# A change to a kernel

A Trainium2 kernel in Tile. Each change is traced through the code before it is run; then its result is given, and at the end why.

## The inputs

From the reference program:

~~~python
kernel_name = 'mk_conv_attn_hybrid_d2_conv_nhwc128_221a8e'
~~~

The reference program's inputs, by name, type and shape:

~~~text
x: float32 [4, 48, 48, 128]
L0_conv_in_proj_w: float32 [512, 128]
L0_conv_conv_w: float32 [256, 1, 3, 3]
L0_conv_conv_b: float32 [256]
L0_conv_x_proj_w: float32 [4, 40, 256]
L0_conv_dt_proj_w: float32 [4, 256, 8]
L0_conv_dt_proj_b: float32 [4, 256]
L0_conv_A_logs: float32 [1024, 16]
L0_conv_Ds: float32 [1024]
L0_conv_norm_g: float32 [256]
L0_conv_norm_b: float32 [256]
L0_conv_out_proj_w: float32 [128, 256]
L1_ffn_sigma: float32 [16]
L1_ffn_phi: float32 [4096, 16]
L1_ffn_M_u: float32 [4, 3, 128, 128]
L1_ffn_M_phi_plus: float32 [4, 16, 128, 128]
L1_ffn_M_phi_minus: float32 [4, 16, 128, 128]
L1_ffn_log_weights: float32 [4]
L1_ffn_gumbel: float32 [4]
~~~

## The kernel

This version passes the check below. Parts that the changes do not touch are left out, as marked.

~~~python
from contextlib import ExitStack
import concourse.bass as bass
import concourse.tile as tile
from concourse import mybir
from concourse.masks import make_identity
from concourse._compat import with_exitstack
F32 = mybir.dt.float32
AF = mybir.ActivationFunctionType
ALU = mybir.AluOpType
AX = mybir.AxisListType
PSUM = bass.MemoryType.PSUM
DRAM = bass.MemoryType.DRAM
P = 128
B, H, W, C = 4, 48, 48, 128
L = H * W
NJ = L // 256
D, NS, R, K = 256, 16, 8, 4
NH = D // P
CS = 384
SUB = 384
NT = L // P
G4, DL, C4, Q4 = 4, 32, 4, 4
# ... lines 23 to 31 stand in the diff
        self.es = ExitStack()
        for p, (bufs, space) in pools.items():
            setattr(self, p, self.es.enter_context(
                tc.tile_pool(name=f"{name}_{p}", bufs=bufs, side=side, space=space, reuse_waits="tile")))
    def close(self):
        self.es.close()
@with_exitstack
def hybrid_kernel(ctx: ExitStack, tc: tile.TileContext, a: dict, out: bass.AP):
    nc = tc.nc
    ctx.enter_context(tc.manual_schedule())
    wp = ctx.enter_context(tc.tile_pool(name="w", bufs=1, side="left"))
    keep = ctx.enter_context(tc.tile_pool(name="keep", bufs=1, side="left"))
    res = ctx.enter_context(tc.tile_pool(name="res", bufs=1, space=DRAM))
    dram = ctx.enter_context(tc.tile_pool(name="dram", bufs=3, space=DRAM))
    psm = ctx.enter_context(tc.tile_pool(name="psm", bufs=1, side="left", space=PSUM))
    ident = wp.tile([P, P], F32, name="ident")
    make_identity(nc, ident)
    mhalf = wp.tile([P, NT], F32, name="mhalf")
    nc.vector.memset(mhalf, -0.5)
    def load(name, shape, src):
        t = wp.tile(shape, F32, name=name)
        nc.scalar.dma_start(t, src)
# ... lines 54 to 59 left out
    A = load("A", [P, K, NH * G4, Q4], a["A_logs"])
# ... lines 61 to 63 left out
    owg = load("owg", [P, NH, C], a["out_proj_wT"].rearrange("(h p) c -> p h c", p=P))
    owb = wp.tile([P, NH, C], F32, name="owb")
# ... lines 66 to 70 left out
    dsum = wp.tile([P, NH], F32, name="dsum")
# ... lines 72 to 74 left out
    gmean = wp.tile([P, C // 4, 4], F32, name="gmean")
    nc.vector.memset(gmean, 0.25)
    nc.gpsimd.affine_select(gmean, gmean, pattern=[[-4, C // 4], [0, 4]], compare_op=ALU.is_ge,
                            fill=0.0, base=0, channel_multiplier=1)
    nc.gpsimd.affine_select(gmean, gmean, pattern=[[4, C // 4], [0, 4]], compare_op=ALU.is_ge,
                            fill=0.0, base=3, channel_multiplier=-1)
    gmean = gmean.rearrange("p g c -> p (g c)")
    dmean = wp.tile([P, P], F32, name="dmean")
    nc.vector.memset(dmean, 1.0 / D)
    nident = wp.tile([P, P], F32, name="nident")
    nc.vector.tensor_scalar_mul(nident, ident, -1.0)
    onerow = wp.tile([64, 1], F32, name="onerow")
    nc.vector.memset(onerow, 0.0)
    nc.gpsimd.affine_select(onerow, onerow, pattern=[[0, 1]], compare_op=ALU.not_equal, fill=1.0,
                            base=-R, channel_multiplier=1)
    spread = wp.tile([64, Q4, C4, DL], F32, name="spread")
    nc.vector.memset(spread, 0.0)
    nc.gpsimd.affine_select(spread, spread, pattern=[[-C4, Q4], [-1, C4], [0, DL]],
                            compare_op=ALU.not_equal, fill=1.0, base=-32, channel_multiplier=1)
    csum = wp.tile([P, DL], F32, name="csum")
    nc.vector.tensor_reduce(csum, ident.rearrange("p (c j) -> p j c", j=DL), AX.X, ALU.add)
    mone = wp.tile([P, 1], F32, name="mone")
    nc.vector.memset(mone, -1.0)
    shift = wp.tile([P, 1], F32, name="shift")
    nc.vector.memset(shift, -SHIFT)
# ... lines 100 to 130 stand in the diff
        st = pool.tile([P, L // SUB, 6], F32, tag="gst", name=f"gst{b}")
        g = pool.tile([P, 5], F32, tag="gg", name=f"gg{b}")
        mv = pool.tile([P, 2], F32, tag="gmv", name=f"gmv{b}")
        xT = pool.tile([P, L], F32, tag="xT", name=f"xT{b}")
        xpad = pool.tile([P, H + 2, W + 2], F32, tag="xpad", name=f"xpad{b}")
        nc.gpsimd.memset(xpad, 0.0)
        xc = xcs[b] = [keep.tile([P, H, W], F32, tag=f"xc{h}", name=f"xc{b}_{h}") for h in range(NH)]
        rows, parts = SUB // W, SUB // P
        def cols(i):
            return slice(i * SUB, (i + 1) * SUB)
        def enter(i):
            now = {}
            def pe():
                x = pool.tile([P, parts, C], F32, tag=f"tok{i % 2}", name=f"x{b}_{i}")
                nc.sync.dma_start(x, a["x"][b, cols(i)].rearrange("(i p) c -> p i c", p=P))
                now["ps"] = mm_tile(f"tr{b}_{i}")
                for t in range(parts):
                    nc.tensor.transpose(now["ps"][:, t * P:(t + 1) * P], x[:, t], ident)
            def rest():
                nc.vector.tensor_copy(xT[:, cols(i)], now["ps"][:, :SUB])
                nc.vector.bn_stats(st[:, i], xT[:, cols(i)])
                if i == L // SUB - 1:
                    nc.vector.bn_aggr(mv, st)
            tasks.append((pe, rest, False))
        def mean():
            now = {}
            def pe():
                now["ps"] = mm_tile(f"gm{b}")
                nc.tensor.matmul(now["ps"][:, 0:1], gmean, mv[:, 0:1], start=True, stop=True)
            def rest():
                nc.vector.tensor_copy(g[:, 0:1], now["ps"][:, 0:1])
                nc.vector.tensor_tensor(g[:, 1:2], mv[:, 0:1], g[:, 0:1], ALU.subtract)
                nc.vector.scalar_tensor_tensor(g[:, 2:3], g[:, 1:2], g[:, 1:2], mv[:, 1:2], ALU.mult, ALU.add)
            tasks.append((pe, rest, True))
        def var():
            now = {}
            def pe():
                now["ps"] = mm_tile(f"gv{b}")
                nc.tensor.matmul(now["ps"][:, 0:1], gmean, g[:, 2:3], start=True, stop=True)
            def rest():
                nc.vector.tensor_scalar_add(g[:, 3:4], now["ps"][:, 0:1], 1e-5)
                nc.gpsimd.tensor_tensor(g[:, 3:4], g[:, 3:4], mhalf[:, 0:1], ALU.pow)
                for i in range(L // SUB):
                    nc.vector.tensor_scalar(xT[:, cols(i)], xT[:, cols(i)], g[:, 0:1], g[:, 3:4],
                                            ALU.subtract, ALU.mult)
            tasks.append((pe, rest, True))
        def proj(h, i, z):
            now = {}
            def pe():
                now["ps"] = mm_tile(f"ip{b}_{h}_{i}_{z}")
                nc.tensor.matmul(now["ps"][:, :SUB], win[:, z * D + h * P:z * D + (h + 1) * P], xT[:, cols(i)],
                                 start=True, stop=True)
            def rest():
                if z:
                    t = pool.tile([P, SUB], F32, tag=f"z{i % 2}", name=f"z{b}_{h}_{i}")
                    nc.scalar.copy(t, now["ps"][:, :SUB])
                    nc.sync.dma_start(zs[h, :, cols(i)], t)
                    return
                nc.scalar.copy(xpad[:, 1 + i * rows:1 + (i + 1) * rows, 1:W + 1],
                               now["ps"][:, :SUB].rearrange("p (r w) -> p r w", w=W))
# ... lines 191 to 215 left out
    def start_y(b):
        yaccs[b] = [keep.tile([P, H, W], F32, tag=f"ya{h}", name=f"ya{b}_{h}") for h in range(NH)]
        for h in range(NH):
            nc.vector.tensor_scalar_mul(yaccs[b][h], xcs[b][h], dsum[:, h:h + 1])
    def in_order(t, k, lo, n):
        if k % 2 == 0:
            return t[:, lo // W:(lo + n) // W, :]
        return t.rearrange("p h w -> p w h")[:, lo // H:(lo + n) // H, :]
    def mm_tile(name):
        return psm.tile([P, 512], F32, tag="mm", name=name)
    class Chunk:
        def __init__(self, b, k, c):
            self.b, self.k, self.lo = b, k, c * CS
            self.name = f"{b}_{k}_{c}"
            self.bc, self.rep = {}, []
            self.rev = k >= 2
            self.first = c == (NCH - 1 if self.rev else 0)
            self.last = c == (0 if self.rev else NCH - 1)
        def scanned(self, g):
            if self.rev:
                return slice((g + 1) * CS - 1, g * CS - 1 if g else None, -1)
            return slice(g * CS, (g + 1) * CS)
        def prep(self, pool):
            k, name, xc = self.k, self.name, xcs[self.b]
            yield
            xd = self.xd = pool.xd.tile([64, CS], F32, tag="xd", name=f"xd{name}")
            bcd = self.bcd = dram.tile([32, CS], F32, tag="bcd", name=f"bcd{name}")
            ps = mm_tile(f"xp{name}")
            for h in range(NH):
                nc.tensor.matmul(ps[:64, :CS], xw[:, h, k, :], in_order(xc[h], k, self.lo, CS),
                                 start=(h == 0), stop=(h == NH - 1))
            yield 2 * CS
            nc.scalar.activation(xd, ps[:64, :CS], AF.Identity, bias=onerow)
            yield
            u, l = [pool.one.tile([P, NH, CS], F32, tag=f"tmp{v}", name=f"{v}{name}") for v in "ul"]
            re = pool.one.tile([P, NH, 2, CS], F32, tag="re", name=f"re{name}")
            for h in range(NH):
                ps = mm_tile(f"dt{name}_{h}")
                nc.tensor.matmul(ps[:, :CS], dtw[:, k, h * P:(h + 1) * P], xd[:R + 1], start=True, stop=True)
                yield CS
                nc.scalar.activation(re[:, h, 1], ps[:, :CS], AF.Abs)
                nc.scalar.activation(re[:, h, 0], ps[:, :CS], AF.Relu)
                if h == 0:
                    nc.sync.dma_start(bcd, xd[32:64])
                yield
            e = re[:, :, 1]
            yield 0
            nc.scalar.activation(e, e, AF.Exp, scale=-1.0)
            nc.scalar.activation(u, e, AF.Identity, bias=1.0)
            yield
# ... lines 266 to 278 stand in the diff
                ps = mm_tile(f"sp{name}_{h}")
                for i, (w, t) in enumerate(((ident, e[:, h]), (nident, u[:, h]), (ident, l[:, h]), (ident, re[:, h, 0]))):
                    nc.tensor.matmul(ps[:, :CS], w, t, start=(i == 0), stop=(i == 3))
                yield 4 * CS
                nc.scalar.copy(re[:, h, 0], ps[:, :CS])
                x = in_order(xc[h], k, self.lo, CS)
                w = x.shape[2]
                nc.vector.tensor_tensor(re[:, h, 1].rearrange("p (r w) -> p r w", w=w),
                                        ps[:, :CS].rearrange("p (r w) -> p r w", w=w), x, ALU.mult)
                if h == 1:
                    store(0)
                yield
            yield 0
            store(1)
            load(0)
            yield
            yield 0
            load(1)
            yield
        def fetch(self, i, pool):
            t = self.bc[i] = pool.one.tile([P, CS], F32, tag=f"bc{i}", name=f"bc{self.name}_{i}")
            for c in range(C4):
                nc.sync.dma_start(t[c * DL:(c + 1) * DL], self.bcd[4 * i + c].partition_broadcast(DL))
    class Unit:
# ... lines 303 to 306 left out
        def spread(self, ps):
            self.bt = ps.tile([P, 512], F32, tag="B", name=f"B{self.name}")
            nc.tensor.matmul(self.bt[:, :CS], spread[32:64, self.q].rearrange("p c j -> p (c j)"),
                             self.ch.xd[32:64], start=True, stop=True)
        def enter(self, pool):
            s = self.s = pool.tile([P, G4, CS], F32, tag="s", name=f"s{self.name}")
            bt = self.ch.bc[self.q] if self.pool else self.bt[:, :CS]
            eng = nc.gpsimd if self.pool else nc.vector
            eng.tensor_tensor(s, self.ch.rep[self.h][:, 1], bt.unsqueeze(1).to_broadcast([P, G4, CS]), ALU.mult)
        def scan(self, g, ps):
            ch = self.ch
            dA = ps.tile([P, 512], F32, tag="dA", name=f"dA{self.name}_{g}")
            nc.scalar.activation(dA[:, :CS], ch.rep[self.h][:, 0, g], AF.Exp,
                                 scale=A[:, ch.k, self.h * G4 + g, self.q:self.q + 1])
            s = self.s.rearrange("p g t -> p (g t)")[:, ch.scanned(g)]
            nc.vector.tensor_tensor_scan(s, dA[:, CS - 1::-1] if ch.rev else dA[:, :CS], s,
                                         0.0 if ch.first else carry[:, self.h, self.q, g:g + 1], ALU.mult, ALU.add)
        def times_c(self):
            ch = self.ch
            if not ch.last:
                end = 0 if ch.rev else CS - 1
                nc.gpsimd.tensor_copy(carry[:, self.h, self.q].unsqueeze(2), self.s[:, :, end:end + 1])
            nc.gpsimd.tensor_tensor(self.s, self.s, ch.bc[Q4 + self.q].unsqueeze(1).to_broadcast([P, G4, CS]), ALU.mult)
        def sum_c(self, ps):
# ... lines 331 to 333 left out
            for g in range(G4):
                nc.tensor.matmul(ch.y[g * DL:(g + 1) * DL, :CS], csum, self.s[:, g], start=(self.q == 0),
# ... lines 336 to 340 left out
    NCH = L // CS
    POOLED = ((0, 3), (1, 1), (1, 3))
    order = [(k, c) for k in range(K) for c in (range(NCH) if k < 2 else reversed(range(NCH)))]
# ... lines 344 to 360 left out
    def scans(b, chunks, preps, front, back, work, work_cols):
# ... lines 362 to 384 left out
        def refill(s, i):
            if 0 <= s < len(units) and s // len(quads) + 1 < len(chunks):
                u, nxt = units[s], chunks[s // len(quads) + 1]
# ... lines 388 to 426 left out
    def epilogue(b, T, pool, ps):
# ... lines 428 to 430 left out
        sq, zr = {}, {}
        nc.sync.dma_start(T, tokens(a["x"][b]))
        def center(i):
            J, m = blocks[i]
            at, n = slice(256 * J, 256 * (J + m)), 256 * m
            mu = ps.two.tile([P, 512], F32, tag="mu", name=f"mu{b}_{i}")
            for h in range(NH):
                nc.tensor.matmul(mu[:, :n], dmean, yf[h][:, at], start=(h == 0), stop=(h == NH - 1))
            sq[i] = pool.tile([P, NH, 512], F32, tag=f"esq{i % 2}", name=f"sq{b}_{i}")
            for h in range(NH):
                v = yf[h][:, at]
                nc.vector.tensor_tensor(v, v, mu[:, :n], ALU.subtract)
                nc.scalar.activation(sq[i][:, h, :n], v, AF.Square)
        def variance(i):
            J, m = blocks[i]
            for t in range(2 * m):
                for h in range(NH):
                    nc.tensor.matmul(var[:, 2 * J + t:2 * J + t + 1],
                                     sq[i][:, h, 256 * (t // 2) + t % 2:256 * (t // 2 + 1):2],
                                     dmean[:, 0:1], start=(h == 0), stop=(h == NH - 1))
        def gate(i):
            J, m = blocks[i]
            at, n = slice(256 * J, 256 * (J + m)), 256 * m
            zr[i] = pool.tile([P, NH, 512], F32, tag=f"zr{i % 2}", name=f"zr{b}_{i}")
            nc.sync.dma_start(zr[i][:, :, :n], zs[:, :, at].rearrange("h p t -> p h t"))
            nc.scalar.activation(zr[i][:, :, :n], zr[i][:, :, :n], AF.Silu)
            for h in range(NH):
                v = yf[h][:, at]
                nc.vector.tensor_tensor(v, v, zr[i][:, h, :n], ALU.mult)
        def project(i):
            J0, m = blocks[i]
            for J in range(J0, J0 + m):
                o = ps.two.tile([P, 2, 2, C], F32, tag="mu", name=f"op{b}_{J}")
                for f in range(2):
                    for h in range(NH):
                        nc.tensor.matmul(o[:, 0, f], yf[h][:, 256 * J + f:256 * (J + 1):2], owg[:, h],
                                         start=(h == 0), stop=(h == NH - 1))
                    for h in range(NH):
                        nc.tensor.matmul(o[:, 1, f], zr[i][:, h, 256 * (J - J0) + f:256 * (J - J0 + 1):2], owb[:, h],
                                         start=(h == 0), stop=(h == NH - 1))
                for f in range(2):
                    t = T[:, J, f]
                    nc.vector.scalar_tensor_tensor(t, o[:, 0, f], rd[:, 2 * J + f:2 * J + f + 1], t, ALU.mult, ALU.add)
                nc.vector.tensor_tensor(T[:, J], T[:, J], o[:, 1], ALU.add)
        n = len(blocks)
        for i in range(n + 1):
            if i < n:
                center(i)
            if i > 0:
                variance(i - 1)
        rd = pool.tile([P, NT], F32, tag="rd", name=f"rd{b}")
        nc.vector.tensor_scalar_add(rd, var[:, :NT], 1e-5)
        nc.gpsimd.tensor_tensor(rd, rd, mhalf, ALU.pow)
        for i in range(n + 1):
            if i < n:
                gate(i)
            if i > 0:
                project(i - 1)
        exp_ln()
    def attention(b, T, pool, ps):
# ... lines 491 to 497 stand in the diff
                    nc.tensor.transpose(p[:, f * P:(f + 1) * P], xn[:, J, f, :], ident)
                nc.scalar.copy(xnT[:, 256 * J:256 * (J + 1)], p[:, :256])
        sm = pool.one.tile([P, NT, len(chunks)], F32, tag="sm", name=f"sm{b}")
        po = [ps.pso.tile([P, 512], F32, tag=f"o{q}", name=f"o{b}_{q}") for q in range(len(chunks))]
        def values(i, e, q):
            lo, w = chunks[q]
            nc.tensor.matmul(po[q][:, :w], xn[:, i // 2, i % 2, :], e[:, lo:lo + w], start=(i == 0), stop=(i == NT - 1))
        e = None
        for i in range(NT + 1):
            nxt = pool.two.tile([P, L], F32, tag="e", name=f"e{b}_{i}") if i < NT else None
            for q, (lo, w) in enumerate(chunks):
                if i < NT:
                    p = ps.pss.tile([P, 512], F32, tag="s", name=f"s{b}_{i}_{q}")
                    nc.tensor.matmul(p[:, :w], xnT[:, i * P:(i + 1) * P], xnT[:, lo:lo + w], start=True, stop=True)
                    nc.scalar.activation(nxt[:, lo:lo + w], p[:, :w], AF.Exp, bias=shift, accum_out=sm[:, i, q:q + 1])
                if i > 0:
                    values(i - 1, e, q)
                yield
            e = nxt
        oT = pool.one.tile([P, L], F32, tag="oT", name=f"oT{b}")
        for q, (lo, w) in enumerate(chunks):
            if q % 2:
                nc.scalar.copy(oT[:, lo:lo + w], po[q][:, :w])
            else:
                nc.vector.tensor_copy(oT[:, lo:lo + w], po[q][:, :w])
        den = pool.one.tile([P, NT], F32, tag="den", name=f"den{b}")
        nc.vector.tensor_reduce(den, sm, AX.X, ALU.add)
        nc.vector.reciprocal(den, den)
        yield
        for i in range(0, NT, 2):
            p = ps.pss.tile([P, 512], F32, tag="s", name=f"otr{b}_{i}")
            for f in range(2):
                nc.tensor.transpose(p[:, f * P:(f + 1) * P], oT[:, (i + f) * P:(i + f + 1) * P], ident)
            for f in range(2):
# ... lines 532 to 540 stand in the diff
        m = one.tile([P, 2], F32, name="m")
        nc.vector.tensor_add(lg, lg, gu)
        nc.vector.tensor_reduce(m[:, 0:1], lg, AX.X, ALU.max)
        nc.vector.tensor_scalar(lg, lg, m[:, 0:1], None, ALU.subtract)
        nc.scalar.activation(lg, lg, AF.Exp)
        nc.vector.tensor_reduce(m[:, 0:1], lg, AX.X, ALU.add)
        nc.vector.reciprocal(m[:, 0:1], m[:, 0:1])
        nc.vector.tensor_scalar_mul(lg, lg, m[:, 0:1])
        nc.vector.tensor_reduce(m[:, 0:1], lg, AX.X, ALU.max)
        nc.vector.tensor_scalar(hard, lg, m[:, 0:1], None, ALU.is_equal)
        nc.vector.memset(m[:, 1:2], 1.0)
        for i in range(NF):
            nc.vector.tensor_tensor(hard[:, i:i + 1], hard[:, i:i + 1], m[:, 1:2], ALU.mult)
            nc.vector.tensor_tensor(m[:, 1:2], m[:, 1:2], hard[:, i:i + 1], ALU.subtract)
        nc.vector.tensor_sub(wts, hard, lg)
        nc.vector.tensor_add(wts, wts, lg)
        sg, quarter = [one.tile([P, KF], F32, name=n) for n in ("sg", "quarter")]
# ... lines 558 to 575 stand in the diff
                nc.sync.dma_start(t, a[src][:, k].rearrange("i d e -> d i e"))
            W = pool.two.tile([P, 2, NF, P], F32, tag="W", name=f"W{k}")
            for i in range(NF):
                nc.scalar.activation(W[:, 0, i], ident, AF.Copy, scale=ws[:, k, i:i + 1])
# ... lines 580 to 710 stand in the diff
    def run(tasks, lag):
        open_ = []
        for pe, rest, after in tasks:
            while open_ and (after or len(open_) == lag):
                open_.pop(0)()
            pe()
            open_.append(rest)
        for rest in open_:
            rest()
    def last(gen):
        for x in gen:
            pass
        return x
    turn = Stage(tc, "p", "left", one=(1, SB))
    begin0 = Stage(tc, "pp", "right", mm=(4, PSUM))
    run(prologue(0, turn.one, lambda name: begin0.mm.tile([P, 512], F32, tag="t", name=name)), 3)
    activate(0)
    turn.close()
    begin0.close()
# ... lines 730 to 735 stand in the diff
        if b == 0:
            work, cols = mixture(back, back), MIX_COLS
        else:
            work, cols = stu(b - 1, back, back), STU_COLS
        scans(b, *begun, front, back, work, cols)
        back.close()
        front.close()
        turn = Stage(tc, f"t{b}", "left", one=(1, SB))
        back = Stage(tc, f"a{b}", "right", one=(1, SB), two=(2, SB))
        T = back.one.tile([P, NJ, 2, C], F32, tag="T", name=f"T{b}")
        ps = Stage(tc, f"e{b}", "right", one=(1, PSUM), two=(3, PSUM))
        epilogue(b, T, turn.one, ps)
        ps.close()
        ps = Stage(tc, f"ap{b}", "right", pss=(2, PSUM), pso=(1, PSUM))
        tasks = prologue(b + 1, turn.one, mm_tile) if b + 1 < B else []
        parts = [f for pe, rest, _ in tasks for f in (pe, rest)]
        at = attention(b, T, back, ps)
        for i in range((NT + 1) * 5):
            next(at)
            if i % 4 < 3 and parts:
                parts.pop(0)()
        assert not parts
        turn.close()
        if b + 1 < B:
            activate(b + 1)
            front = Stage(tc, f"f{b + 1}", "left", one=(1, SB), xd=(3, SB), rep=(3, SB))
            pieces = begin_scans(b + 1, front)
        else:
            pieces = iter(())
        begun = None
        def piece():
            return next(pieces, begun) or begun
        for _ in at:
            begun = piece()
        for _ in begin_stu(b, T, back, ps):
            begun = piece()
        for x in pieces:
            begun = x or begun
        if b + 1 < B:
# ... lines 775 to 781 stand in the diff
def kernel(**inputs):
    import numpy as np
    import concourse.bacc as bacc
    from concourse.bass_utils import run_bass_kernel_spmd
    i = {n: np.asarray(v) for n, v in inputs.items()}
    l0, l1 = "L0_conv_", "L1_ffn_"
    xw = np.zeros((D, K, 64), np.float32)
# ... lines 789 to 796 stand in the diff
        "conv_w": i[l0 + "conv_w"].reshape(D, 9),
        "conv_b": i[l0 + "conv_b"],
        "x_proj_wT": xw,
        "dt_proj_wT": np.concatenate([i[l0 + "dt_proj_w"].transpose(2, 0, 1), i[l0 + "dt_proj_b"][None]]),
        "A_logs": i[l0 + "A_logs"].reshape(K, NH * G4, DL, Q4, C4).transpose(4, 2, 0, 1, 3).reshape(P, K, NH * G4, Q4),
        "Ds": i[l0 + "Ds"],
        "norm_g": i[l0 + "norm_g"],
        "norm_b": i[l0 + "norm_b"],
        "out_proj_wT": i[l0 + "out_proj_w"].T,
        "sigma": i[l1 + "sigma"],
        "phi": phi,
        "M_u": i[l1 + "M_u"],
        "M_phi_plus": i[l1 + "M_phi_plus"],
        "M_phi_minus": i[l1 + "M_phi_minus"],
        "log_weights": i[l1 + "log_weights"],
        "gumbel": i[l1 + "gumbel"],
# ... lines 813 to 815 left out
    for n, v in lay.items():
        arrays[f"in_{n}"] = v = np.ascontiguousarray(v)
        aps[n] = nc.dram_tensor(f"in_{n}", v.shape, mybir.dt.from_np(v.dtype), kind="ExternalInput").ap()
    out = nc.dram_tensor("out_0", (B, L, C), F32, kind="ExternalOutput").ap()
# ... lines 820 to 822 left out
    return r.results[0]["out_0"].reshape(B, H, W, C)
~~~

## The check

Each version is built for the chip and then run in the instruction-level simulator with its race detector on. The run must end, and the outputs must be finite and agree with the reference within bounds. A version can fail by a data race, a semaphore race, a deadlock, NaN or inf, wrong values, a read of memory that it has not written, or a refusal by the build. The simulator fills memory that was never written with NaN and refuses most reads of bytes that still belong to an earlier tile. Tile gives a tile its slot at its first write; tiles of one tag take their slots in the order in which the code first writes them, while other ready work may be reordered; a deadlock over slots is found when the kernel is built.

## Change 1, to the kernel above

~~~diff
--- before.py
+++ after.py
@@ -23,9 +23,11 @@
 KF = 16
 NF = 4
 LA = L // 2
-CONV = 288
-PLACE = [3, 2, 1, 0]
-BLOCKS = [(0, 288, 0, 144), (288, 576, 2, 0), (576, 864, 3, 0), (864, 1152, 3, 0)]
+LF = LA // 2
+NM = (LF + P - 1) // P
+KP = [min(P, LF - J * P) for J in range(NM)]
+SLOT = 2 * (LF + 1)
+BLOCKS = [(0, 128, 0, 72), (128, 256, 2, 16), (256, 384, 4, 32), (384, 512, 5, 0), (512, 576, 5, 0)]
 SHIFT = 55.0
 class Stage:
     def __init__(self, tc, name, side, **pools):
@@ -100,31 +102,26 @@
     carry = wp.tile([P, NH, Q4, G4], F32, name="carry")
     zs = res.tile([NH, P, L], F32, name="zd")
     td = res.tile([L, C], F32, name="td")
-    ud = res.tile([P, 2, LA + 1], F32, name="ud")
-    gd = res.tile([KF, P, 2, NF, C], F32, name="gd")
-    mud = res.tile([P, NF, 3, C], F32, name="mud")
+    ud = res.tile([P, 2 + L], F32, name="ud")
+    gd = res.tile([KF, P, 2, 2 * NF - 2, C], F32, name="gd")
+    mud = res.tile([P, 2 * NF - 2, 3, C], F32, name="mud")
+    fd = res.tile([KF, 3, 2, LF + P], F32, name="fd")
     def tokens(x):
         return x.rearrange("(J p f) c -> p J f c", p=P, f=2)
     def exp_ln():
         nc.scalar.preload_act_table_set("natural_log_exp_and_others")
-    def normed(t, dst, eps, pool, name):
-        n, m = NT, NT // 3
-        s = pool.tile([P, n], F32, tag="ln_s", name=f"ln_s{name}")
-        v = pool.tile([P, n], F32, tag="ln_v", name=f"ln_v{name}")
-        src, d3 = (x.rearrange("p J f c -> p (J f) c") for x in (t, dst))
-        for i in range(3):
-            at = slice(i * m, (i + 1) * m)
-            x, d, si, vi = src[:, at], d3[:, at], s[:, at], v[:, at]
-            sq = pool.tile([P, m, C], F32, tag="ln_sq", name=f"ln_sq{name}_{i}")
-            nc.vector.tensor_reduce(si, x, AX.X, ALU.add)
-            nc.vector.tensor_scalar_mul(si, si, 1.0 / C)
-            nc.vector.tensor_tensor(d, x, si.unsqueeze(2).to_broadcast([P, m, C]), ALU.subtract)
-            nc.scalar.activation(sq, d, AF.Square)
-            nc.vector.tensor_reduce(vi, sq, AX.X, ALU.add)
-            nc.vector.tensor_scalar(vi, vi, 1.0 / C, eps, ALU.mult, ALU.add)
-            nc.gpsimd.tensor_tensor(vi, vi, mhalf[:, :m], ALU.pow)
-            nc.vector.tensor_tensor(d, d, vi.unsqueeze(2).to_broadcast([P, m, C]), ALU.mult)
-            yield i
+    def normed_block(x, d, eps, pool, name):
+        k, m = x.shape[:2]
+        s, v = [pool.tile([P, NT], F32, tag=f"ln_{n}", name=f"ln_{n}{name}")[:k, :m] for n in "sv"]
+        sq = pool.tile([P, NT // 3, C], F32, tag="ln_sq", name=f"ln_sq{name}")[:k, :m]
+        nc.vector.tensor_reduce(s, x, AX.X, ALU.add)
+        nc.vector.tensor_scalar_mul(s, s, 1.0 / C)
+        nc.vector.tensor_tensor(d, x, s.unsqueeze(2).to_broadcast([k, m, C]), ALU.subtract)
+        nc.scalar.activation(sq, d, AF.Square)
+        nc.vector.tensor_reduce(v, sq, AX.X, ALU.add)
+        nc.vector.tensor_scalar(v, v, 1.0 / C, eps, ALU.mult, ALU.add)
+        nc.gpsimd.tensor_tensor(v, v, mhalf[:k, :m], ALU.pow)
+        nc.vector.tensor_tensor(d, d, v.unsqueeze(2).to_broadcast([k, m, C]), ALU.mult)
     xcs, yaccs, us = {}, {}, {}
     def prologue(b, pool, mm_tile):
         tasks = []
@@ -266,13 +263,14 @@
             yield 0
             nc.scalar.activation(l, u, AF.Ln)
             nc.scalar.activation(u, u, AF.Identity, bias=mone)
-            d = dram.tile([NH, 2, P, CS], F32, tag="dtdu", name=f"dtdud{name}")
+            d = dram.tile([NH, DL, 2, G4, CS], F32, tag="dtdu", name=f"dtdud{name}")
             def store(h):
-                nc.sync.dma_start(d[h].rearrange("s p t -> p s t"), re[:, h])
+                for g in range(G4):
+                    nc.sync.dma_start(d[h, :, :, g], re[g * DL:(g + 1) * DL, h])
             def load(h):
                 rep = pool.rep.tile([P, 2, G4, CS], F32, tag="rep", name=f"rep{name}_{h}")
                 for c in range(C4):
-                    nc.sync.dma_start(rep[c * DL:(c + 1) * DL], d[h].rearrange("s (g p) t -> p s g t", p=DL))
+                    nc.sync.dma_start(rep[c * DL:(c + 1) * DL], d[h])
                 self.rep.append(rep)
             yield
             for h in range(NH):
@@ -491,7 +489,9 @@
         chunks = [(lo, min(512, L - lo)) for lo in range(0, L, 512)]
         xn = pool.one.tile([P, NJ, 2, C], F32, tag="xn", name=f"xn{b}")
         xnT = pool.one.tile([P, L], F32, tag="xnT", name=f"xnT{b}")
-        for i in normed(T, xn, 1e-5, pool.two, f"a{b}"):
+        for i in range(3):
+            x, d = (t.rearrange("p J f c -> p (J f) c")[:, 6 * i:6 * i + 6] for t in (T, xn))
+            normed_block(x, d, 1e-5, pool.two, f"a{b}_{i}")
             for J in range(3 * i, 3 * i + 3):
                 p = ps.pss.tile([P, 512], F32, tag="s", name=f"xtr{b}_{J}")
                 for f in range(2):
@@ -532,9 +532,17 @@
                 t = T[:, i // 2, f, :]
                 nc.vector.scalar_tensor_tensor(t, p[:, f * P:(f + 1) * P], den[:, i + f:i + f + 1], t, ALU.mult, ALU.add)
             yield
-    MIX_COLS = KF * 2 * 2 * (3 + 2 + 1 + 1) * C
-    def mixture(pool, ps):
-        one = pool.one
+    MIX_COLS = KF * 2 * 2 * (6 + 3) * C
+    ws = wp.tile([P, KF, NF], F32, name="ws")
+    def weights(one):
+        ph = one.tile([KF, 2, 2, LF + P + 1], F32, name="ph")
+        nc.sync.dma_start(ph, a["phi"])
+        fc = one.tile([KF, 3, 2, LF + P], F32, name="fc")
+        n = LF + P
+        nc.vector.tensor_copy(fc[:, 0], ph[:, :, 0, :n])
+        nc.vector.tensor_sub(fc[:, 1], ph[:, :, 1, 1:], ph[:, :, 0, :n])
+        nc.vector.tensor_sub(fc[:, 2], ph[:, :, 1, :n], ph[:, :, 0, :n])
+        nc.sync.dma_start(fd, fc)
         lg, gu, hard, wts = [one.tile([P, NF], F32, name=n) for n in ("lg", "gu", "hard", "wts")]
         nc.sync.dma_start(lg, a["log_weights"].partition_broadcast(P))
         nc.sync.dma_start(gu, a["gumbel"].partition_broadcast(P))
@@ -558,18 +566,18 @@
         nc.sync.dma_start(sg, a["sigma"].partition_broadcast(P))
         nc.vector.memset(quarter, 0.25)
         nc.gpsimd.tensor_tensor(sg, sg, quarter, ALU.pow)
-        ws = one.tile([P, KF, NF], F32, name="ws")
         for i in range(NF):
             nc.vector.tensor_scalar_mul(ws[:, :, i], sg, wts[:, i:i + 1])
         mu = one.tile([P, NF, 3, C], F32, name="mu")
         nc.sync.dma_start(mu, a["M_u"].rearrange("i j d e -> d i j e"))
-        mum = one.tile([P, NF, 3, C], F32, name="mum")
-        for i in range(NF):
-            t = mum[:, PLACE[i]]
-            nc.vector.tensor_scalar_mul(t, mu[:, i], wts[:, i:i + 1])
-            if 0 < i < NF - 1:
-                nc.vector.tensor_tensor(t, t, mum[:, PLACE[i - 1]], ALU.add)
+        mum = one.tile([P, 2 * NF - 2, 3, C], F32, name="mum")
+        nc.vector.tensor_scalar_mul(mum[:, 5], mu[:, 0], wts[:, 0:1])
+        for i in range(1, NF):
+            nc.vector.tensor_scalar_mul(mum[:, 6 - 2 * i], mu[:, i], wts[:, i:i + 1])
+            if i < NF - 1:
+                nc.vector.tensor_tensor(mum[:, 5 - 2 * i], mum[:, 7 - 2 * i], mum[:, 6 - 2 * i], ALU.add)
         nc.sync.dma_start(mud, mum)
+    def mixture(pool, ps):
         for k in range(KF):
             M = [pool.two.tile([P, NF, C], F32, tag=f"M{j}", name=f"M{j}_{k}") for j in range(2)]
             for t, src in zip(M, ("M_phi_plus", "M_phi_minus")):
@@ -580,131 +588,172 @@
                 nc.scalar.activation(W[:, 1, i], nident, AF.Copy, scale=ws[:, k, i:i + 1])
             yield 0
             for q in range(2):
-                p = ps.psc.tile([P, NF, C], F32, tag="c", name=f"G{k}_{q}")
-                for i in range(NF):
-                    n = NF - 1 - i
-                    for j in range(2):
-                        if n:
-                            nc.tensor.matmul(p[:, 1:1 + n], W[:, q if j else 0, i],
-                                             M[j][:, i].unsqueeze(1).to_broadcast([P, n, C]),
-                                             start=(i == 0 and j == 0), stop=(i == NF - 2 and j == 1))
-                        else:
-                            nc.tensor.matmul(p[:, 0], W[:, q if j else 0, i], M[j][:, i],
-                                             start=(j == 0), stop=(j == 1))
-                        yield max(n, 1) * C
-                G = pool.two.tile([P, NF, C], F32, tag="Gm", name=f"Gm{k}_{q}")
-                nc.scalar.copy(G, p)
-                nc.sync.dma_start(gd[k, :, q], G)
+                G = pool.two.tile([P, 3, 2, C], F32, tag="Gm", name=f"Gm{k}_{q}")
+                for j in (1, 0):
+                    p = ps.psc.tile([P, 3, C], F32, tag="c", name=f"G{k}_{q}_{j}")
+                    for i in range(NF):
+                        n = NF - 1 - i if j else 1
+                        if i == (NF - 1 if j else 0):
+                            continue
+                        for t in range(2):
+                            nc.tensor.matmul(p[:, :n] if j else p[:, NF - 1 - i], W[:, q if t else 0, i],
+                                             M[t][:, i].unsqueeze(1).to_broadcast([P, n, C]) if j else M[t][:, i],
+                                             start=(t == 0 and (i == 0 or not j)),
+                                             stop=(t == 1 and (i == NF - 2 or not j)))
+                            yield n * C
+                    nc.scalar.copy(G[:, :, j], p)
+                nc.sync.dma_start(gd[k, :, q], G.rearrange("p s j c -> p (s j) c"))
     def begin_stu(b, T, pool, ps):
-        u = us[b] = keep.tile([P, NJ, 2, C], F32, tag="u", name=f"u{b}")
-        uT = pool.one.tile([P, 2, LA + 1], F32, tag="uT", name=f"uT{b}")
+        u = keep.tile([P, NM, 4, C], F32, tag="u", name=f"u{b}")
+        sums = keep.tile([P, NM, 2, C], F32, tag="us", name=f"us{b}")
+        us[b] = u, sums
         nc.sync.dma_start(tokens(td), T)
-        nc.vector.memset(uT[:, :, 0:1], 0.0)
-        for i in normed(T, u, 1e-5, pool.two, f"u{b}"):
+        t = pool.one.tile([P, NM, 4, C], F32, tag="tu", name=f"tu{b}")
+        whole = L // 512
+        nc.sync.dma_start(t[:, :whole], td[:512 * whole].rearrange("(J p j) c -> p J j c", p=P, j=4))
+        nc.sync.dma_start(t[:KP[-1], whole], td[512 * whole:].rearrange("(p j) c -> p j c", j=4))
+        uT = pool.one.tile([P, 2 + L], F32, tag="uT", name=f"uT{b}")
+        nc.vector.memset(uT[:, 0:2], 0.0)
+        yield
+        for J in range(NM):
+            k = KP[J]
+            normed_block(t[:k, J], u[:k, J], 1e-5, pool.two, f"u{b}_{J}")
+            nc.vector.tensor_tensor(sums[:k, J], u[:k, J, 0:2], u[:k, J, 2:4], ALU.add)
             yield
-            for J in range(3 * i, 3 * i + 3):
-                p = ps.pss.tile([P, 512], F32, tag="s", name=f"utr{b}_{J}")
-                for f in range(2):
-                    nc.tensor.transpose(p[:, f * P:(f + 1) * P], u[:, J, f, :], ident)
-                nc.scalar.copy(uT[:, :, 1 + J * P:1 + (J + 1) * P], p[:, :256].rearrange("c (f p) -> c f p", f=2))
+            p = ps.pss.tile([P, 512], F32, tag="s", name=f"utr{b}_{J}")
+            for j in range(4):
+                nc.tensor.transpose(p[:, j * k:(j + 1) * k], u[:k, J, j], ident[:k, :k])
+            nc.scalar.copy(uT[:, 2 + 512 * J:2 + 512 * J + 4 * k].rearrange("c (p j) -> c j p", j=4),
+                           p[:, :4 * k].rearrange("c (j p) -> c j p", j=4))
         nc.sync.dma_start(ud, uT)
-    STU_COLS = sum(2 * ((3 + 2 * KF) * (hi - lo + extra) + hi - lo)
-                   + 4 * KF * sum(hi - max(lo, J * P) for J in range((hi + P - 1) // P)) for lo, hi, s, extra in BLOCKS)
+    STU_COLS = sum(KF * 12 * sum(hi - max(lo, J * P) for J in range((hi + P - 1) // P))
+                   + (2 * KF + 3) * 4 * (hi - lo + extra) + 4 * (hi - lo) for lo, hi, place, extra in BLOCKS)
     def stu(b, pool, ps):
-        u = us[b]
-        items = [(blk, f, k) for blk in BLOCKS for f in range(2) for k in range(KF)]
-        tts, Gs, U, now, slots, nxt = {}, {}, {}, {}, {}, [0]
-        def by_parity(x, lo, f):
-            return x.rearrange("(i p f) c -> p i f c", p=96, f=2)[:, lo // 96:(lo + CONV) // 96, f]
-        def fetch(n):
-            while nxt[0] < len(items):
-                i = nxt[0]
-                (lo, hi, s, extra), f, k = items[i]
+        u, sums = us[b]
+        items = [(blk, k) for blk in BLOCKS for k in range(KF)]
+        tts, Gs, Q, U, now, nxt = {}, {}, {}, {}, {}, [0]
+        def slots(n):
+            (lo, hi, place, extra), k = items[n]
+            m = min(3, SLOT // (2 * (hi + 1)))
+            return [range(i, min(i + m, 3)) for i in range(0, 3, m)]
+        order = [(n, cs) for n in range(len(items)) for cs in slots(n)]
+        def fetch(n, c):
+            held = next(i for i, (j, cs) in enumerate(order) if j == n and c in cs)
+            while nxt[0] < min(held + 4, len(order)):
+                i, cs = order[nxt[0]]
+                (lo, hi, place, extra), k = items[i]
                 w = hi + 1
-                slots[i] = 1 if 2 * w <= LA + 2 else 2
-                if sum(slots[j] for j in range(n, i + 1)) > 4:
-                    break
-                ts = [pool.four.tile([P, LA + 2], F32, tag="tt", name=f"tt{b}_{i}_{j}") for j in range(slots[i])]
-                tts[i] = [ts[0][:, :w], ts[0][:, w:2 * w] if slots[i] == 1 else ts[1][:, :w]]
-                for q in range(2):
-                    row = a["phi"][k, q]
-                    nc.sync.dma_start(tts[i][q], bass.AP(row.tensor, row.offset + LA + 1 - w, [[1, P], [1, w]]))
+                t = pool.four.tile([P, SLOT], F32, tag="tt", name=f"tt{b}_{i}_{cs[0]}")
+                t = t[:, :2 * len(cs) * w].rearrange("p (e i) -> p e i", i=w)
+                row = fd[k, cs[0], 0]
+                nc.sync.dma_start(t, bass.AP(row.tensor, row.offset + LF - hi,
+                                             [[1, P], [LF + P, 2 * len(cs)], [1, w]]))
+                for x in cs:
+                    tts[i, x] = t[:, 2 * (x - cs[0]):2 * (x - cs[0]) + 2]
                 nxt[0] += 1
         def fetch_G(n):
             if n < len(items):
-                (lo, hi, s, extra), f, k = items[n]
+                (lo, hi, place, extra), k = items[n]
                 m = 2 if extra else 1
                 Gs[n] = pool.two.tile([P, 2, 2, C], F32, tag="G", name=f"G{b}_{n}")
-                nc.sync.dma_start(Gs[n][:, :, :m], gd[k, :, :, s:s + m])
-        def conv(n, q):
-            (lo, hi, s, extra), f, k = items[n]
-            g = (f + q) % 2
-            back = 1 if (q == 1 and f == 0) else 0
-            p = ps.psc.tile([P, 512], F32, tag="c", name=f"cv{b}_{n}_{q}")
+                nc.sync.dma_start(Gs[n][:, :, :m], gd[k, :, :, place:place + m])
+        def conv(n, c, g):
+            (lo, hi, place, extra), k = items[n]
+            w = hi - lo
+            first = lo - (g == 1 and c != 1)
+            nw = hi - first
+            t = tts[n, c]
+            p = ps.psc.tile([P, 512], F32, tag="c", name=f"cv{b}_{n}_{c}_{g}")
+            p2 = p[:, :2 * nw].rearrange("p (e m) -> p e m", e=2)
             nb = (hi + P - 1) // P
             for J in range(nb):
-                at = max(lo, J * P)
-                end = J * P + back - 1
-                nc.tensor.matmul(p[:, at - lo:CONV], u[:, J, g, :],
-                                 tts[n][q][:, hi - 1 - at + J * P + back:end if end >= 0 else None:-1],
+                at, kp = max(first, J * P), KP[J]
+                end = J * P - 1
+                x = (sums[:kp, J, g], u[:kp, J, 2 + g], u[:kp, J, g])[c]
+                nc.tensor.matmul(p2[:, :, at - first:], x, t[:kp, :, hi - 1 - at + J * P:end if end >= 0 else None:-1],
                                  start=(J == 0), stop=(J == nb - 1))
                 if J < nb - 1:
-                    yield hi - at
-            U[n, q] = pool.two.tile([P, CONV], F32, tag=f"U{q}", name=f"U{b}_{n}_{q}")
-            nc.scalar.copy(U[n, q], p[:, :CONV])
-            yield hi - at
+                    yield 2 * (hi - at)
+            if c == 0:
+                if g == 0:
+                    U[n] = pool.two.tile([P, 8 * P], F32, tag="U", name=f"U{b}_{n}")[:, :8 * w].rearrange(
+                        "p (i m) -> p i m", i=8)
+                Q[g] = pool.one.tile([P, 2 * (P + 1)], F32, tag=f"Q{g}", name=f"Q{b}_{n}_{g}")[:, :2 * nw]
+                nc.scalar.copy(Q[g], p[:, :2 * nw])
+            else:
+                if g == 0:
+                    dst, src, q = U[n][:, c - 1::6], p[:, :2 * w], Q[g]
+                elif c == 1:
+                    dst, src = U[n][:, 2:6:3], p[:, :2 * w]
+                    q = Q[g].rearrange("p (e m) -> p e m", e=2)[:, :, 1:]
+                else:
+                    dst, src, q = U[n][:, 3:5], p[:, 1:1 + 2 * w], Q[g][:, 1:1 + 2 * w]
+                src, q = [x if len(x.shape) == 3 else x.rearrange("p (e m) -> p e m", e=2) for x in (src, q)]
+                nc.vector.tensor_tensor(dst, src, q, ALU.add)
+            yield 2 * (hi - at)
         def begin(n):
-            (lo, hi, s, extra), f, k = items[n]
+            (lo, hi, place, extra), k = items[n]
             m = 2 if extra else 1
-            if f == 0:
-                now["x"] = pool.one.tile([P, 2, CONV + 1], F32, tag="ux", name=f"ux{b}_{n}")
-                nc.sync.dma_start(now["x"], ud[:, :, lo:hi + 1])
-                now["mu"] = pool.one.tile([P, 2, 3, C], F32, tag="mue", name=f"mue{b}_{n}")
-                nc.sync.dma_start(now["mu"][:, :m], mud[:, s:s + m])
-            now["T", n] = pool.two.tile([96, CONV // 96, C], F32, tag="res", name=f"res{b}_{n}")
-            nc.sync.dma_start(now["T", n], by_parity(td, lo, f))
+            now["x"] = pool.one.tile([P, 2 + 512], F32, tag="ux", name=f"ux{b}_{n}")
+            nc.sync.dma_start(now["x"][:, :2 + 4 * (hi - lo)], ud[:, 4 * lo:4 * hi + 2])
+            now["mu"] = pool.one.tile([P, 2, 3, C], F32, tag="mue", name=f"mue{b}_{n}")
+            nc.sync.dma_start(now["mu"][:, :m], mud[:, place:place + m])
+            now["T", n] = pool.two.tile([P, 4, C], F32, tag="res", name=f"res{b}_{n}")
+            nc.sync.dma_start(now["T", n][:hi - lo], td[4 * lo:4 * hi].rearrange("(p j) c -> p j c", j=4))
+        def parts(w, extra):
+            return ((w, 1), (extra, 0)) if extra else ((w, 0),)
         def ar(n):
-            (lo, hi, s, extra), f, k = items[n]
-            p = now["p"] = ps.psp.tile([P, 512], F32, tag="p", name=f"pr{b}_{n}")
-            for i, w in enumerate((CONV, extra) if extra else (CONV,)):
+            (lo, hi, place, extra), k = items[n]
+            w = hi - lo
+            p = ps.psp.tile([P, 512], F32, tag="p", name=f"pr{b}_{n}")
+            now["p"] = p = p[:, :4 * w].rearrange("p (f r m) -> p f r m", f=2, r=2)
+            for i, (v, x) in enumerate(parts(w, extra)):
                 for j in range(3):
-                    g, back = (f + j) % 2, (j + 1 - f) // 2
-                    nc.tensor.matmul(p[:, :w], now["mu"][:, 1 - i if extra else 0, j, :], now["x"][:, g, 1 - back:1 - back + w],
+                    src = now["x"][:, 2 - j:2 - j + 4 * w].rearrange("p (m r f) -> p f r m", f=2, r=2)
+                    nc.tensor.matmul(p[:, :, :, :v], now["mu"][:, x, j, :], src[:, :, :, :v],
                                      start=(i == 0 and j == 0), stop=False)
-            yield 3 * (CONV + extra)
+            yield 3 * 4 * (w + extra)
         def project(n):
-            (lo, hi, s, extra), f, k = items[n]
+            (lo, hi, place, extra), k = items[n]
+            w = hi - lo
+            p = now["p"].rearrange("p f r m -> p (f r) m")
             for q in range(2):
-                for i, w in reversed(list(enumerate((CONV, extra) if extra else (CONV,)))):
-                    nc.tensor.matmul(now["p"][:, :w], Gs[n][:, q, 1 - i if extra else 0, :], U[n, q][:, :w], start=False,
-                                     stop=(k == KF - 1 and q == 1 and i == 0))
-                yield CONV + extra
+                for v, x in reversed(parts(w, extra)):
+                    nc.tensor.matmul(p[:, :, :v], Gs[n][:, q, x, :], U[n][:, 4 * q:4 * q + 4, :v], start=False,
+                                     stop=(k == KF - 1 and q == 1 and v == w))
+                yield 4 * (w + extra)
             if k == KF - 1:
-                now["o"] = pool.one.tile([P, CONV], F32, tag="o", name=f"o{b}_{n}")
-                nc.scalar.copy(now["o"], now["p"][:, :CONV])
+                now["o"] = pool.one.tile([P, 512], F32, tag="o", name=f"o{b}_{n}")
+                nc.scalar.copy(now["o"][:, :4 * w], now["p"].rearrange("p f r m -> p (f r m)"))
         def end(n):
-            (lo, hi, s, extra), f, k = items[n]
-            p = ps.psc.tile([P, 512], F32, tag="c", name=f"ot{b}_{n}")
-            for i in range(CONV // 96):
-                nc.tensor.transpose(p[:96, i * P:(i + 1) * P], now["o"][:, i * 96:(i + 1) * 96], ident)
-            t = now.pop(("T", n - KF + 1))
-            nc.vector.tensor_tensor(t, t, p[:96, :CONV // 96 * C].rearrange("p (i c) -> p i c", c=C), ALU.add)
-            nc.sync.dma_start(by_parity(out[b], lo, f), t)
-            yield CONV
-        fetch(0)
-        for n, (_, f, k) in enumerate(items):
+            (lo, hi, place, extra), k = items[n]
+            w = hi - lo
+            p = ps.psc.tile([P, 4, C], F32, tag="c", name=f"ot{b}_{n}")
+            for f in range(2):
+                for r in range(2):
+                    i = 2 * f + r
+                    nc.tensor.transpose(p[:w, 2 * r + f], now["o"][:, i * w:(i + 1) * w], ident)
+            t = now.pop(("T", n - KF + 1))[:w]
+            nc.vector.tensor_tensor(t, t, p[:w], ALU.add)
+            nc.sync.dma_start(out[b, 4 * lo:4 * hi].rearrange("(p j) c -> p j c", j=4), t)
+            yield 4 * w
+        fetch(0, 0)
+        for n, (_, k) in enumerate(items):
             if k == 0:
                 begin(n)
-            yield from conv(n, 0)
-            fetch(n)
-            if n > 0:
-                yield from project(n - 1)
-            fetch_G(n)
-            yield from conv(n, 1)
-            if k == 0 and n > 0:
-                yield from end(n - 1)
-            if k == 0:
-                yield from ar(n)
+            for c in range(3):
+                for g in range(2):
+                    yield from conv(n, c, g)
+                    fetch(n, c)
+                    if (c, g) == (0, 1) and n > 0:
+                        yield from project(n - 1)
+                        fetch_G(n)
+                    elif n == 0 and (c, g) == (0, 0):
+                        fetch_G(0)
+                    if (c, g) == (1, 1) and k == 0:
+                        if n > 0:
+                            yield from end(n - 1)
+                        yield from ar(n)
         yield from project(len(items) - 1)
         yield from end(len(items) - 1)
     SB = bass.MemoryType.SB
@@ -730,6 +779,9 @@
     front = Stage(tc, "f0", "left", one=(1, SB), xd=(3, SB), rep=(3, SB))
     begun = last(begin_scans(0, front))
     start_y(0)
+    once = Stage(tc, "once", "right", one=(1, SB))
+    weights(once.one)
+    once.close()
     for b in range(B):
         back = Stage(tc, f"b{b}", "right", s=(6, SB), one=(1, SB), two=(2, SB), four=(4, SB),
                      psa=(2, PSUM), psy=(1, PSUM), psB=(1, PSUM), psc=(2, PSUM), psp=(1, PSUM))
@@ -775,7 +827,7 @@
             start_y(b + 1)
         ps.close()
         back.close()
-    back = Stage(tc, "end", "right", one=(1, SB), two=(2, SB), four=(4, SB), psc=(2, PSUM), psp=(1, PSUM))
+    back = Stage(tc, "end", "right", one=(1, SB), two=(2, SB), four=(4, SB), psc=(4, PSUM), psp=(1, PSUM))
     for _ in stu(B - 1, back, back):
         pass
     back.close()
@@ -789,8 +841,8 @@
     xp = i[l0 + "x_proj_w"].transpose(2, 0, 1)
     xw[:, :, :R] = xp[:, :, :R]
     xw[:, :, 32:] = xp[:, :, R:]
-    phi = np.zeros((KF, 2, LA + P), np.float32)
-    phi[:, :, :LA] = i[l1 + "phi"][:L].reshape(LA, 2, KF).transpose(2, 1, 0)[:, :, ::-1]
+    phi = np.zeros((KF, 2, 2, LF + P + 1), np.float32)
+    phi[..., :LF] = i[l1 + "phi"][:L].reshape(LF, 2, 2, KF).transpose(3, 2, 1, 0)[..., ::-1]
     lay = {
         "x": i["x"].reshape(B, L, C),
         "in_proj_wT": i[l0 + "in_proj_w"].T,
~~~

### Trace

1. The diff, hunk by hunk.
- Constants: `LF` = 576, `NM` = 5, `KP` = [128,128,128,128,64], `SLOT` = 1154, five `BLOCKS`.
- DRAM: `ud` [P,2306], `gd` and `mud` with six places, new `fd` [16,3,2,704]; `normed` becomes `normed_block`.
- `prep`: `d` is [NH,DL,2,G4,CS], four stores per half.
- `attention`: three `normed_block` calls.
- `weights`: writes `fd`, `ws` (now in `wp`), `mum`.
- `mixture`: two PSUM tiles [P,3,C] per `q`.
- `begin_stu`: tags `u`, `us`, `tu`, `uT`.
- `stu`: three filters, tags `tt`, `Q0`, `Q1`, `U`, `ux`, `res`, `o`; PSUM tags `c`, `p`.
- Stage `once`; final `psc` 4; host `phi` [16,2,2,705].

2. `prep`. The store puts channel g·32+p at `d[h,p,s,g]`; the load gives `rep[c*32+p,s,g]` the same channel as the old `(g p)` view. Shapes [32,2,384] and [32,2,4,384] match.

3. Filters. With lag τ = 4a+2r+q, `ph[k,q,r,i]` = φ(a = 575−i), zero for i ≥ 576. Write f_r[a] for φ(4a+2r+q). Then `fc0` = f0[a]; `fc2` = f1[a]−f0[a]; `fc1` reads `ph[:,:,1,1:]`, so f1[a−1]−f0[a], where a=0 reads `ph[576]` = 0. For i ≥ 576 all three are 0, so negative lags vanish. `weights` writes `fd` and `ws` before any reader is traced.

4. `fetch` addressing. `t[p,e,i]` = `fd[k,c,q][576−hi+p+i]`, the largest index 576+127 = 703 < 704. Slot packing `min(3, SLOT // (2*(hi+1)))`: hi=128 → 3 (774 columns), 256 → 2 (1028), 384 and 512 → 1, 576 → 1154/1154 = 1. All fit. The source is DRAM, so the partition step of 1 is an ordinary overlapping read.

5. `conv` indices. Column m reads i = hi−1−m+128J, so the `fd` index is 575−(m−128J−p): lag a = m−m′. The slice length is (hi−1−at+128J)−(128J−1) = hi−at, equal to the output width. The largest i: hi=256, first=127, J=0 gives 128; J=1 gives at=128, i=255; hi=128, first=−1 gives i = 128 ≤ w−1 = 128. In range.
Does first=−1 break? `at = max(first, J * P)` = max(−1,0) = 0, so the i=128 figure is wrong: it is 127, and the matmul writes `p2[:, :, 1:]`. Column 0 of `p2` is not written.

6. Following that. Block 0 has lo=0, so for g=1, c=0: `first` = −1, `nw` = 129, `nb` = 1. The only matmul has J=0, at=0, and writes `p2[:, :, 1:129]`, i.e. flat columns 1..128 and 130..257 of `p`. Columns 0 and 129 get no write. `start=True` does not help: the Trainium skill, "PSUM — Partial Sum Buffer", states that the first matmul of a group clears the written-bits over the bank, not the data, and unwritten bytes keep old content.
Then `nc.scalar.copy(Q[g], p[:, :2 * nw])` reads columns 0..257, including 0 and 129. The tile `cv{b}_0_0_1` is fresh; its bank in `psc` was last used by another tile or never written under this name. No memset is printed, and `conv` is printed whole. This is a read of bytes the tile does not own, at b=0, n=0, the second `conv` call.

7. Is it only a harmless read? For c=2, g=1: `src = p[:, 1:1 + 2 * w]`, flat columns 1..256: e=0 takes 1..128 (q=0, m=0..127), e=1 takes 129..256, which is q=1 at m−1, beginning at column 129. That column must be 0 for lo=0 (the m=−1 term). It is unwritten in `p`, and `Q[1]` holds the copy of an unwritten column, so it feeds `U[n][:, 4, 0]`, then `project`, then output token. The value is consumed, not discarded. For lo ≥ 128, first = lo−1 ≥ 0 and J=0 has at=first, so all columns are written; only block 0 is affected, for all 16 k and all 4 b.

8. Which comes first: the stale read or NaN? With `psc=(2, PSUM)`, call (0,0) takes one slot and writes columns 0..255, call (0,1) the other. For b=0's `stu`, which runs in stage `b1`, the PSUM banks of `psc` were used by `mixture` and attention before, so columns 0 and 129 still hold earlier tiles' bytes. The simulator refuses such a read; had they never been written it would still be a read of unwritten memory.

9. Does the build stop earlier? Matmul outputs: 2·nw ≤ 258, `ar` and `project` 4w ≤ 512, `mixture` 384 columns, all inside one bank. `Q` is sized 258. Access patterns in `ar` have three free dims ([f,r,m]) on both operands; the Trainium skill does not say what the limit is for a moving operand, so this stays open. Transposes with k=64 use `ident[:64,:64]` and outputs [128,64]. The `tensor_tensor` in `conv` has one PSUM input. The final stage: `psm` 1 + `psc` 4 + `psp` 1 = 6 banks.

10. SBUF growth per partition. `keep`: `u` 10240 against 9216, `us` 5120 new: +6144. `wp`: `ws` +256. Stage `b`: `tt` unchanged at 4616×4; `U` 2×4096 against 4×1152 (+3584); `Q` +2064; `ux` 2056 against 2312; `res` +1024; `o` +896; for b=0 `mu`, `mum` leave (−12 KiB) while `Gm` adds 2 KiB. Stage `a`: `tu` +10240. Stage `once`: `ph` 11280, `fc` 16896, `mu` 6144, `mum` 9216, alive only with `front`. The totals need omitted pools and cannot be formed; a space refusal remains possible.

11. Slots. `fetch` allocates up to `held+3` after `conv(n,c,g)`; the slot reused belongs to entry held−1, whose readers were traced earlier. Four live entries, four bufs. `G` n is fetched after `project(n-1)`; `U` n is first written at c=1, after `project(n-1)`. `end(n-1)` precedes `ar(n)` and follows the copy out of tag `p`. `res` has two bufs for the old and new block. No cycle.

12. Remaining values. `mum`: places 5, 4, 3, 2, 1, 0 are written by i=0, i=1 (4, then 3), i=2 (2, then 1), i=3 (0). `mixture` j=0 restarts a group per slot of one bank, each group finished before the next start. Extras 72, 144, 288 times 4 give tokens 288, 576, 1152, the old boundaries. In `ar`, i=0 covers all columns with start, the narrower part adds.

13. Weighing. The read in step 6 is certain on every schedule once the build succeeds, and its bytes reach the output. A refusal for space or for the `ar` patterns would come earlier but is only possible. The expected first failure is the read of PSUM columns 0 and 129 that the tile never wrote.

Verdict before the run: it reads memory that it has not written, or goes out of bounds (chance of passing: 4 in 100).

### Result

The version read memory that it had not written, or went out of bounds.

~~~text
RuntimeError: Attempt to read data for psum tensor cv0_0_0_1_8635 (id: 1331) accessed memory that's potentially conflicting with
  - o0_2_7735 (line 501, id: 1179)
~~~

## Trying a fix

Steps 5 to 7 found it. `cv0_0_0_1` is the tile of b=0, n=0, c=0, g=1, whose columns 0 and 129 no matmul writes; `o0_2` is attention's tile for q=2, whose bytes they still hold. The repair must write zeros there: the m=−1 filter column i=hi is already loaded and reads `fd` from 576 up.

~~~diff
--- before.py
+++ after.py
@@ -668,5 +668,5 @@
             nb = (hi + P - 1) // P
             for J in range(nb):
-                at, kp = max(first, J * P), KP[J]
+                at, kp = max(first, J * P) if J else first, KP[J]
                 end = J * P - 1
                 x = (sums[:kp, J, g], u[:kp, J, 2 + g], u[:kp, J, g])[c]
~~~

For block 0 and g=1 the J=0 matmul now starts at −1: the filter slice runs from 128 down to 0, 129 wide, matching `p2`, and i=128 reads zeros. The same line serves c=0 and c=2; blocks with `lo` above 0 are unchanged. The yielded columns grow by 4 per k, over an already inexact `STU_COLS`; left-out `scans` lines likely tolerate that. A race or value fault hidden behind the stopped run remains the larger risk. Chance of passing: 80 in 100.

The patched version passed the check.

The pass confirms that the extra column removes the refused read and that outputs stay within bounds; the patched version was not run on a chip. It cures the fault and gives up no part of the change and no overlap. The forecast guessed that the left-out `scans` lines tolerate the longer yields; the pass agrees, but `STU_COLS` now falls short of the yields for each `g == 1` group with c=0 or c=2: by two columns in each of the first two blocks, and by four, six and eight in the third, fourth and fifth, since block 0's J=0 matmul and every matmul whose `J * P` lies below `lo` start one column earlier than `max(lo, J * P)`. No printed line needs the same repair.

## Why change 1 failed

The deciding rule is the check's: most reads of bytes that still belong to an earlier tile are refused, that of `nc.scalar.copy` here among them. Before the change `conv` began every output at `lo`, never below 0, and took the odd step through `back` in the filter slice, so its J=0 matmul wrote all `CONV` columns that the copy read.

A chip would be harmed (not run). The Trainium skill, "PSUM — Partial Sum Buffer", states that the first matmul clears bits, not data, so stale bytes stay readable and would reach the output.

The trace in hindsight. Steps 5, 6 and 7 decided it, and they hold. Step 8 expected a refusal over an earlier tile's bytes, and the run bore that out.

Step 12 misnames its numbers: the extras in `BLOCKS` are 72, 16 and 32, while 72, 144 and 288 are `lo + extra`; the token boundaries 288, 576 and 1152 are right.

The build succeeded, which settles the space doubt of step 10 (resting on left-out pools) and the `ar` pattern doubt of step 9 for the builder. The patched version's pass supports steps 11 and 12 in the simulator.

To carry over. When a block's window start is shifted back by one and can go negative, run the first block by hand and compare the columns the clamped matmul writes with the columns the evacuation reads. A `start=True` matmul does not zero the PSUM columns it skips.
